# Repacking the tile layout so two batches share the partitions as halves, with row-tiled matmuls and the residual add spread over three engines

A Trainium2 kernel in raw Bass, reviewed for correctness before it was run.

## The reference

~~~python
import numpy as np
import jax
import jax.numpy as jnp
def _softmax(x, axis=-1):
    return jax.nn.softmax(x, axis=axis)
def _gelu(x):
    return jax.nn.gelu(x, approximate=True)
def _silu(x):
    return jax.nn.silu(x)
def _sigmoid(x):
    return jax.nn.sigmoid(x)
def _layernorm(x, axis=-1, eps=1e-05):
    m = jnp.mean(x, axis=axis, keepdims=True)
    v = jnp.var(x, axis=axis, keepdims=True)
    return (x - m) / jnp.sqrt(v + eps)
def _scatter_add(tgt, idx, src, axis=0):
    return tgt.at[idx].add(src)
def _segment_sum(src, seg, n):
    return jax.ops.segment_sum(src, seg, n)
kernel_name = 'mk_cond_resid_d1_seqx_r2_f87d8e'
def setup_inputs(seed: int=0):
    np.random.seed(seed)
    _w = jnp.asarray
    def _rec_inputs():
        import jax
        import jax.numpy as jnp
        _rk = jax.random.key(seed)
        x = -7.109e-05 + 0.9999 * jax.random.normal(jax.random.fold_in(_rk, 1), (128, 128, 1024), jnp.float32)
        _lenS = 128 - jax.random.randint(jax.random.fold_in(_rk, 7), (128,), 0, max(1, 128 // 4) + 1, jnp.int32)
        _lenS2 = 128 - jax.random.randint(jax.random.fold_in(_rk, 8), (128,), 0, max(1, 128 // 4) + 1, jnp.int32)
        itok_B_0_7 = jax.random.randint(jax.random.fold_in(_rk, 11), (128,), 0, 8, jnp.int32)
        return (x, itok_B_0_7)
    x, itok_B_0_7 = _rec_inputs()
    def _L0_cond_setup():
        import jax, jax.numpy as jnp
        import numpy as np
        B, C, D, T, N_SUBJECTS = (128, 128, 128, 1024, 8)
        key = jax.random.key(seed)
        kx, ks, kw = jax.random.split(key, 3)
        x = jax.random.normal(kx, (B, C, T), dtype=jnp.float32)
        subjects = jax.random.randint(ks, (B,), 0, N_SUBJECTS, dtype=jnp.int64)
        weights = jax.random.normal(kw, (N_SUBJECTS, C, D), dtype=jnp.float32) * (1.0 / C ** 0.5)
        return {'x': x, 'subjects': subjects, 'weights': weights}
    _L0_cond_all = _L0_cond_setup()
    _L0_cond_in = {k: v for k, v in _L0_cond_all.items() if k in ('weights',)}
    del _L0_cond_all
    return {'x': x, 'itok_B_0_7': itok_B_0_7, 'L0_cond_weights': _L0_cond_in['weights']}
def reference(x, itok_B_0_7, L0_cond_weights):
    import jax
    import jax.numpy as jnp
    def _L0_cond_ref(x, subjects, weights):
        import jax, jax.numpy as jnp
        import numpy as np
        B, C, D, T, N_SUBJECTS = (128, 128, 128, 1024, 8)
        w = weights[subjects]
        out = jnp.einsum('bct,bcd->bdt', x, w)
        return out
    x = x + _L0_cond_ref(x, itok_B_0_7, L0_cond_weights)
    return x
_drawn_inputs = setup_inputs
def setup_inputs(seed=0):
    import zlib
    import numpy as np
    out = dict(_drawn_inputs(seed))
    spreads = {}
    factors = {}
    for name, (base, spread) in spreads.items():
        noise = np.random.default_rng([zlib.crc32(name.encode()), seed]).standard_normal(out[name].shape)
        drawn = base * np.exp(spread * noise) if base else spread * noise
        out[name] = jnp.asarray(drawn.astype(out[name].dtype))
    for name, factor in factors.items():
        out[name] = (out[name] * factor).astype(out[name].dtype)
    return out
~~~

## The kernel before

This version passed the check below.

~~~python
import numpy as np
import concourse.bass as bass
from concourse import mybir
from contextlib import ExitStack
PSUM_BANK_COLS = 512
PSUM_BANKS = 8
DMA_INC = 16
PER_TILE = 2
SLOTS = 8
def subject_residual_kernel(nc, x, subjects, weights, out):
    f32, i32 = mybir.dt.float32, mybir.dt.int32
    B, C, T = x.shape
    S, _, D = weights.shape
    assert C == D == nc.NUM_PARTITIONS
    TILES = B // PER_TILE
    LAPS = TILES // SLOTS
    LAP_BATCHES = SLOTS * PER_TILE
    BANKS = T // PSUM_BANK_COLS
    PRODUCTS = PSUM_BANKS // (BANKS * PER_TILE)
    x_of_tile = x.rearrange("(n k) c t -> n c k t", k=PER_TILE)
    out_of_tile = out.rearrange("(n k) c t -> n c k t", k=PER_TILE)
    with ExitStack() as ctx:
        x_ring = ctx.enter_context(nc.sbuf_tensor("x_ring", [C, SLOTS, PER_TILE, T], f32))
        weight_bank = ctx.enter_context(nc.sbuf_tensor("weight_bank", [C, S, D], f32))
        weight_ring = ctx.enter_context(nc.sbuf_tensor("weight_ring", [C, LAP_BATCHES, D], f32))
        subject_row = ctx.enter_context(nc.sbuf_tensor("subject_row", [1, B], i32))
        product = [ctx.enter_context(nc.psum_tensor(f"product{i}", [D, PER_TILE, T], f32)) for i in range(PRODUCTS)]
        subjects_in = ctx.enter_context(nc.semaphore("subjects_in"))
        weights_in = ctx.enter_context(nc.semaphore("weights_in"))
        x_in = [ctx.enter_context(nc.semaphore(f"x_in{s}")) for s in range(SLOTS)]
        x_out = [ctx.enter_context(nc.semaphore(f"x_out{s}")) for s in range(SLOTS)]
        picked = ctx.enter_context(nc.semaphore("picked"))
        multiplied = ctx.enter_context(nc.semaphore("multiplied"))
        added = ctx.enter_context(nc.semaphore("added"))
        block = ctx.enter_context(nc.Block())
        @block.sync
        def _(sp):
            sp.dma_start(weight_bank[:, :, :], weights.rearrange("s c d -> c s d")).then_inc(weights_in, DMA_INC)
            for t in range(TILES):
                slot, lap = t % SLOTS, t // SLOTS
                if lap:
                    sp.wait_ge(x_out[slot], DMA_INC * lap)
                sp.dma_start(x_ring[:, slot, :, :], x_of_tile[t]).then_inc(x_in[slot], DMA_INC)
        @block.gpsimd
        def _(pool):
            pool.wait_ge(subjects_in, DMA_INC)
            pool.wait_ge(weights_in, DMA_INC)
            with pool.Fori(0, LAPS) as lap:
                for slot in range(SLOTS):
                    pool.wait_ge(multiplied, lap * SLOTS + (slot + 1))
                    for k in range(PER_TILE):
                        n = slot * PER_TILE + k
                        subject = pool.value_load(subject_row[0:1, bass.ds(lap * LAP_BATCHES + n, 1)],
                                                  min_val=0, max_val=S - 1)
                        copied = pool.tensor_copy(weight_ring[:, n, :], weight_bank[:, bass.ds(subject, 1), :])
                    copied.then_inc(picked, 1)
        @block.tensor
        def _(pe):
            pe.sem_inc(multiplied, SLOTS)
            with pe.Fori(0, LAPS) as lap:
                for slot in range(SLOTS):
                    pe.wait_ge(picked, lap * SLOTS + (slot + 1))
                    pe.wait_ge(added, lap * SLOTS + (slot + 1))
                    pe.wait_ge(x_in[slot], lap * DMA_INC + DMA_INC)
                    for k in range(PER_TILE):
                        for n in range(BANKS):
                            cols = slice(n * PSUM_BANK_COLS, (n + 1) * PSUM_BANK_COLS)
                            last = pe.matmul(product[slot % PRODUCTS][:, k, cols],
                                             weight_ring[:, slot * PER_TILE + k, :],
                                             x_ring[:, slot, k, cols], start=True, stop=True)
                    last.then_inc(multiplied, 1)
        @block.vector
        def _(dve):
            dve.sem_inc(added, PRODUCTS)
            for t in range(TILES):
                slot = t % SLOTS
                dve.wait_ge(multiplied, SLOTS + t + 1)
                dve.tensor_tensor(x_ring[:, slot, :, :], product[t % PRODUCTS][:, :, :], x_ring[:, slot, :, :],
                                  mybir.AluOpType.add).then_inc(added, 1)
        @block.scalar
        def _(act):
            act.dma_start(subject_row[0:1, :], subjects.rearrange("(one b) -> one b", one=1)).then_inc(subjects_in, DMA_INC)
            for t in range(TILES):
                slot = t % SLOTS
                act.wait_ge(added, PRODUCTS + t + 1)
                act.dma_start(out_of_tile[t], x_ring[:, slot, :, :]).then_inc(x_out[slot], DMA_INC)
            for slot in range(SLOTS):
                act.wait_ge(x_out[slot], DMA_INC * LAPS)
def kernel(x, itok_B_0_7, L0_cond_weights):
    import concourse.bacc as bacc
    from concourse.bass_utils import run_bass_kernel_spmd
    nc = bacc.Bacc("TRN2", target_bir_lowering=False, num_devices=1)
    arrays = {"x": np.ascontiguousarray(x), "subjects": np.ascontiguousarray(itok_B_0_7),
              "weights": np.ascontiguousarray(L0_cond_weights)}
    given = [nc.dram_tensor(name, a.shape, mybir.dt.from_np(a.dtype), kind="ExternalInput").ap()
             for name, a in arrays.items()]
    out = nc.dram_tensor("out", arrays["x"].shape, mybir.dt.float32, kind="ExternalOutput").ap()
    subject_residual_kernel(nc, *given, out)
    return run_bass_kernel_spmd(nc, [arrays], core_ids=[0]).results[0]["out"]
~~~

## The change

Each tile packs two batches into the 128 partitions, 64 partitions per batch with two adjacent channels per partition, so every load and store moves one 8 KiB contiguous run per partition. The product of each batch becomes two accumulating K=64 matmuls on its own half of the PE array, with weight columns permuted so that outputs land near their residual. The vector engine does three quarters of the residual add, and the scalar engine carries the last quarter across partitions for GpSimd to add. GpSimd picks weights four tiles ahead of its joins.

~~~diff
--- before.py
+++ after.py
@@ -2,91 +2,140 @@
 import concourse.bass as bass
 from concourse import mybir
 from contextlib import ExitStack
 PSUM_BANK_COLS = 512
-PSUM_BANKS = 8
 DMA_INC = 16
-PER_TILE = 2
 SLOTS = 8
+PICK_AHEAD = 4
+PRODUCTS = 2
 def subject_residual_kernel(nc, x, subjects, weights, out):
     f32, i32 = mybir.dt.float32, mybir.dt.int32
     B, C, T = x.shape
     S, _, D = weights.shape
     assert C == D == nc.NUM_PARTITIONS
-    TILES = B // PER_TILE
+    H, R = C // 2, 2
+    TILES = B // 2
     LAPS = TILES // SLOTS
-    LAP_BATCHES = SLOTS * PER_TILE
     BANKS = T // PSUM_BANK_COLS
-    PRODUCTS = PSUM_BANKS // (BANKS * PER_TILE)
-    x_of_tile = x.rearrange("(n k) c t -> n c k t", k=PER_TILE)
-    out_of_tile = out.rearrange("(n k) c t -> n c k t", k=PER_TILE)
+    LOW, HIGH = slice(0, H), slice(H, C)
+    add = mybir.AluOpType.add
+    x_of_tile = x.rearrange("(n a) (h r) t -> n (a h) (r t)", a=2, r=R)
+    out_of_tile = out.rearrange("(n a) (h r) t -> n (a h) (r t)", a=2, r=R)
     with ExitStack() as ctx:
-        x_ring = ctx.enter_context(nc.sbuf_tensor("x_ring", [C, SLOTS, PER_TILE, T], f32))
-        weight_bank = ctx.enter_context(nc.sbuf_tensor("weight_bank", [C, S, D], f32))
-        weight_ring = ctx.enter_context(nc.sbuf_tensor("weight_ring", [C, LAP_BATCHES, D], f32))
+        x_ring = ctx.enter_context(nc.sbuf_tensor("x_ring", [C, SLOTS, R, T], f32))
+        weight_halves = ctx.enter_context(nc.sbuf_tensor("weight_halves", [C, S // 2, R, D], f32))
+        weight_bank = ctx.enter_context(nc.sbuf_tensor("weight_bank", [C, S, R, D], f32))
+        weight_ring = ctx.enter_context(nc.sbuf_tensor("weight_ring", [C, SLOTS, R, D], f32))
+        crossed = ctx.enter_context(nc.sbuf_tensor("crossed", [C, 2, T], f32))
         subject_row = ctx.enter_context(nc.sbuf_tensor("subject_row", [1, B], i32))
-        product = [ctx.enter_context(nc.psum_tensor(f"product{i}", [D, PER_TILE, T], f32)) for i in range(PRODUCTS)]
+        product = [[ctx.enter_context(nc.psum_tensor(f"product{i}_{a}", [D, T], f32)) for a in range(2)]
+                   for i in range(PRODUCTS)]
         subjects_in = ctx.enter_context(nc.semaphore("subjects_in"))
         weights_in = ctx.enter_context(nc.semaphore("weights_in"))
+        bank_low = ctx.enter_context(nc.semaphore("bank_low"))
+        bank_high = ctx.enter_context(nc.semaphore("bank_high"))
         x_in = [ctx.enter_context(nc.semaphore(f"x_in{s}")) for s in range(SLOTS)]
         x_out = [ctx.enter_context(nc.semaphore(f"x_out{s}")) for s in range(SLOTS)]
         picked = ctx.enter_context(nc.semaphore("picked"))
         multiplied = ctx.enter_context(nc.semaphore("multiplied"))
-        added = ctx.enter_context(nc.semaphore("added"))
+        summed = ctx.enter_context(nc.semaphore("summed"))
+        copied = ctx.enter_context(nc.semaphore("copied"))
+        joined = ctx.enter_context(nc.semaphore("joined"))
         block = ctx.enter_context(nc.Block())
         @block.sync
         def _(sp):
-            sp.dma_start(weight_bank[:, :, :], weights.rearrange("s c d -> c s d")).then_inc(weights_in, DMA_INC)
+            sp.dma_start(weight_halves[:, :, :, :],
+                         weights.rearrange("(i a) (h r) d -> (a h) i (r d)", a=2, r=R)).then_inc(weights_in, DMA_INC)
             for t in range(TILES):
                 slot, lap = t % SLOTS, t // SLOTS
                 if lap:
                     sp.wait_ge(x_out[slot], DMA_INC * lap)
                 sp.dma_start(x_ring[:, slot, :, :], x_of_tile[t]).then_inc(x_in[slot], DMA_INC)
+        @block.vector
+        def _(dve):
+            dve.sem_inc(summed, PRODUCTS)
+            dve.wait_ge(weights_in, DMA_INC)
+            for i in range(S // 2):
+                for place, parity in ((0, 0), (1, 1)):
+                    cols = slice(place * H, (place + 1) * H)
+                    dve.tensor_copy(weight_bank[LOW, 2 * i, :, cols], weight_halves[LOW, i, :, parity::2])
+                    last = dve.tensor_copy(weight_bank[LOW, 2 * i + 1, :, cols], weight_halves[HIGH, i, :, parity::2])
+            last.then_inc(bank_low, 1)
+            with dve.Fori(0, LAPS) as lap:
+                for slot in range(SLOTS):
+                    low, high = product[slot % PRODUCTS]
+                    dve.wait_ge(multiplied, lap * SLOTS + (slot + 1))
+                    dve.tensor_tensor(x_ring[LOW, slot, 0, :], low[LOW, :], x_ring[LOW, slot, 0, :], add)
+                    dve.tensor_tensor(x_ring[HIGH, slot, 0, :], high[HIGH, :], x_ring[HIGH, slot, 0, :], add)
+                    dve.tensor_tensor(x_ring[LOW, slot, 1, :], low[HIGH, :], x_ring[LOW, slot, 1, :], add).then_inc(summed, 1)
+        @block.scalar
+        def _(act):
+            act.dma_start(subject_row[0:1, :], subjects.rearrange("(one b) -> one b", one=1)).then_inc(subjects_in, DMA_INC)
+            act.sem_inc(copied, PRODUCTS)
+            act.wait_ge(weights_in, DMA_INC)
+            for i in range(S // 2):
+                for place, parity in ((0, 1), (1, 0)):
+                    cols = slice(place * H, (place + 1) * H)
+                    act.copy(weight_bank[HIGH, 2 * i, :, cols], weight_halves[LOW, i, :, parity::2])
+                    last = act.copy(weight_bank[HIGH, 2 * i + 1, :, cols], weight_halves[HIGH, i, :, parity::2])
+            last.then_inc(bank_high, 1)
+            for t in range(TILES + 1):
+                if t < TILES:
+                    high = product[t % PRODUCTS][1]
+                    act.wait_ge(multiplied, t + 1)
+                    if t >= 2:
+                        act.wait_ge(joined, t - 1)
+                    act.copy(crossed[HIGH, t % 2, :], high[LOW, :]).then_inc(copied, 1)
+                if t:
+                    act.wait_ge(summed, PRODUCTS + t)
+                    act.wait_ge(joined, t)
+                    slot = (t - 1) % SLOTS
+                    act.dma_start(out_of_tile[t - 1], x_ring[:, slot, :, :]).then_inc(x_out[slot], DMA_INC)
+            for slot in range(SLOTS):
+                act.wait_ge(x_out[slot], DMA_INC * LAPS)
         @block.gpsimd
         def _(pool):
+            def pick(tile, slot):
+                for a, half in enumerate((LOW, HIGH)):
+                    subject = pool.value_load(subject_row[0:1, bass.ds(tile * 2 + a, 1)], min_val=0, max_val=S - 1)
+                    done = pool.tensor_copy(weight_ring[half, slot, :, :], weight_bank[half, bass.ds(subject, 1), :, :])
+                done.then_inc(picked, 1)
+            def join(tile, slot):
+                pool.wait_ge(copied, tile + (PRODUCTS + 1))
+                pool.tensor_tensor(x_ring[HIGH, slot, 1, :], crossed[HIGH, slot % 2, :], x_ring[HIGH, slot, 1, :],
+                                   add).then_inc(joined, 1)
             pool.wait_ge(subjects_in, DMA_INC)
-            pool.wait_ge(weights_in, DMA_INC)
-            with pool.Fori(0, LAPS) as lap:
-                for slot in range(SLOTS):
-                    pool.wait_ge(multiplied, lap * SLOTS + (slot + 1))
-                    for k in range(PER_TILE):
-                        n = slot * PER_TILE + k
-                        subject = pool.value_load(subject_row[0:1, bass.ds(lap * LAP_BATCHES + n, 1)],
-                                                  min_val=0, max_val=S - 1)
-                        copied = pool.tensor_copy(weight_ring[:, n, :], weight_bank[:, bass.ds(subject, 1), :])
-                    copied.then_inc(picked, 1)
+            pool.wait_ge(bank_low, 1)
+            pool.wait_ge(bank_high, 1)
+            for tile in range(PICK_AHEAD):
+                pick(tile, tile)
+            for tile in range(PICK_AHEAD):
+                join(tile, tile)
+                pick(tile + PICK_AHEAD, tile + PICK_AHEAD)
+            with pool.Fori(0, LAPS - 1) as lap:
+                for j in range(SLOTS):
+                    slot = (j + PICK_AHEAD) % SLOTS
+                    tile = lap * SLOTS + (j + PICK_AHEAD)
+                    join(tile, slot)
+                    pick(tile + PICK_AHEAD, (slot + PICK_AHEAD) % SLOTS)
+            for tile in range(TILES - PICK_AHEAD, TILES):
+                join(tile, tile % SLOTS)
         @block.tensor
         def _(pe):
-            pe.sem_inc(multiplied, SLOTS)
             with pe.Fori(0, LAPS) as lap:
                 for slot in range(SLOTS):
                     pe.wait_ge(picked, lap * SLOTS + (slot + 1))
-                    pe.wait_ge(added, lap * SLOTS + (slot + 1))
+                    pe.wait_ge(summed, lap * SLOTS + (slot + 1))
+                    pe.wait_ge(copied, lap * SLOTS + (slot + 1))
                     pe.wait_ge(x_in[slot], lap * DMA_INC + DMA_INC)
-                    for k in range(PER_TILE):
-                        for n in range(BANKS):
-                            cols = slice(n * PSUM_BANK_COLS, (n + 1) * PSUM_BANK_COLS)
-                            last = pe.matmul(product[slot % PRODUCTS][:, k, cols],
-                                             weight_ring[:, slot * PER_TILE + k, :],
-                                             x_ring[:, slot, k, cols], start=True, stop=True)
+                    for n in range(BANKS):
+                        cols = slice(n * PSUM_BANK_COLS, (n + 1) * PSUM_BANK_COLS)
+                        for r in range(R):
+                            for a, half in enumerate((LOW, HIGH)):
+                                last = pe.matmul(product[slot % PRODUCTS][a][:, cols], weight_ring[half, slot, r, :],
+                                                 x_ring[half, slot, r, cols], start=r == 0, stop=r == R - 1,
+                                                 tile_position=(a * H, 0))
                     last.then_inc(multiplied, 1)
-        @block.vector
-        def _(dve):
-            dve.sem_inc(added, PRODUCTS)
-            for t in range(TILES):
-                slot = t % SLOTS
-                dve.wait_ge(multiplied, SLOTS + t + 1)
-                dve.tensor_tensor(x_ring[:, slot, :, :], product[t % PRODUCTS][:, :, :], x_ring[:, slot, :, :],
-                                  mybir.AluOpType.add).then_inc(added, 1)
-        @block.scalar
-        def _(act):
-            act.dma_start(subject_row[0:1, :], subjects.rearrange("(one b) -> one b", one=1)).then_inc(subjects_in, DMA_INC)
-            for t in range(TILES):
-                slot = t % SLOTS
-                act.wait_ge(added, PRODUCTS + t + 1)
-                act.dma_start(out_of_tile[t], x_ring[:, slot, :, :]).then_inc(x_out[slot], DMA_INC)
-            for slot in range(SLOTS):
-                act.wait_ge(x_out[slot], DMA_INC * LAPS)
 def kernel(x, itok_B_0_7, L0_cond_weights):
     import concourse.bacc as bacc
     from concourse.bass_utils import run_bass_kernel_spmd
     nc = bacc.Bacc("TRN2", target_bir_lowering=False, num_devices=1)
~~~

## The check

The check is the build for the chip, then a run in the instruction-level simulator with its race detector on. The run must end, and the outputs must be finite and agree with the reference within bounds. The ways it can end:

A. it passes
B. a data race: two accesses to the same memory (SBUF, PSUM or DRAM) that nothing orders, a PSUM bank conflict among them
C. a semaphore race: a wait that different increments can meet, or an increment or clear that is not ordered with a wait and can change what the wait sees
D. deadlock or hang: instructions wait on each other for ever, whether the build finds the cycle, the simulator stops, or the run times out
E. NaN or inf turns up in an output or on the way
F. wrong values: finite, but they differ from the reference by more than the check allows
G. a read of memory that was never written or still holds another tile's data, or an access out of bounds
H. the build refuses the kernel: no space, an operand or instruction that the hardware rules do not allow, or a check of the builder such as low-precision accumulation
I. the chip stops the program with an error

## The review, before the run

**Layout.** In `"(n a) (h r) t -> n (a h) (r t)"`, a has stride 131072 and h has stride 2048 with count 64, so (a h) merges. Partition a·64+h holds batch 2n+a, channels 2h and 2h+1. The weights merge likewise (16384 = 64·256).

**Column permutation.** For LOW, even d go to product rows 0–63 and odd d to rows 64–127. For HIGH it is the reverse.
- `low[LOW]` → (a=0, r=0), `high[HIGH]` → (a=1, r=0) and `low[HIGH]` → (a=0, r=1) all match.
- `crossed[HIGH]`, copied from `high[LOW]`, → (a=1, r=1) matches.
- `weight_bank` rows 2i and 2i+1 come from the LOW and HIGH halves of `weight_halves`, which is right for both destinations.

**Space.** SBUF use is about 92.5 KiB per partition. The four products are 4 KiB each and fill exactly eight PSUM banks.

**Accumulation.** Each (a, n) group owns a whole bank, with `start=r == 0` and `stop=r == R - 1`. The interleaved groups a=0 and a=1 sit in different banks, so neither clears the other's bits and the two row tiles never share a bank.

**Product reuse.** Tile t waits for `summed` and `copied` ≥ t+1. Both start at 2, so tile t−2 has been read by DVE and ACT. `summed` rides on the third add, after the other two on the same in-order engine.

**weight_ring.** `pick(T)` follows `join(T-4)`. That join waits for `copied` ≥ T−1, so tile T−4 is copied and PE has finished it. The slot's old user is T−8, so it is free. Picks cover 0–3, 4–7 and 8–63; joins cover 0–3, 4–59 and 60–63. Slots agree: (j+4)%8 for the join, j for the pick. The largest subject index is (48+11+4)·2+1 = 127.

**crossed.** ACT waits for `joined` ≥ t−1 before writing `t % 2`, so join t−2 is done. Slot parity equals tile parity.

**x_ring.** PE waits for `x_in`. DVE follows through `multiplied`, and Pool through `copied` after `multiplied`. DVE and Pool write disjoint rectangles. The store of tile t−1 waits for `summed` ≥ 2+t and `joined` ≥ t, which are the exact counts. The reload waits for `x_out`.

**Deadlock.** ACT at t needs PE tile t. That needs pick t (after join t−4), tile t−2 summed and copied, and the store of tile t−8 issued at ACT step t−7. All are earlier, and the tail step `t == TILES` stores tile 63.

**Semaphores.** Each counter has one producing engine. The `sem_inc` seeds follow the pattern of the old `added`. No two DMAs on one slot semaphore are in flight together.

**Uninitialised data.** Only the HIGH half of `crossed` is read, and it is always written first. All of `weight_bank` is filled before `bank_low` and `bank_high`.

**Least trusted place.** DVE reads `high[HIGH, :]` while ACT reads `high[LOW, :]`. These are the same two banks, and nothing orders the reads. The quadrants differ: 2–3 for DVE, 0–1 for ACT. The Trainium skill's "PSUM — Partial Sum Buffer" says engines collide per bank and 32-partition quadrant, and that different quadrants of one bank ran clean. A checker that works by whole bank would object.

**Build rules.**
- `low[HIGH, :]` with `x_ring[LOW, ...]` starts its inputs at partitions 64 and 0. One is in PSUM, and the skill's "VectorE: DVE Perf Modes" page describes the refusal as comparing the SBUF inputs.
- Pool's two SBUF inputs both start at 64.
- `tile_position=(a * H, 0)` agrees with the operand and output start partitions.
- The DMA sides have different ranks, [128,2,1024] against [128,2048], with equal counts and order. A strict shape check in the builder would refuse this. The old `tensor_copy` already accepted [128,128] against [128,1,128], which shows leniency for that instruction only.

**Numerics.** Everything stays fp32, and splitting K into two accumulated halves changes only rounding.

A 66%, B 14%, C 1%, D 3%, E 1%, F 3%, G 1%, H 10%, I 1%

Forecast: A

## The result

The version passed the check. It also gave the right result on a Trainium2 chip.

## Why

No variant with a part left out was run, so the ordering below is read from the code. The pass and the right chip result agree with it.

**Two engines on one product.** DVE reads `high[HIGH, :]` while ACT copies `high[LOW, :]`, and no semaphore orders those two reads. They share the two banks of the second product but use partitions 64–127 and 0–63, so no 32-partition quadrant is common. Had both readers used one half of one product without a wait, they could have met in bank and quadrant (not run).

**PE against the readers.** `pe.wait_ge(summed, lap * SLOTS + (slot + 1))` and the same wait on `copied` start from seeds of 2. Tile 2 needs 3, so one real increment each, and tile 0 is then both summed and copied. Seeds of 3 would let PE overwrite a product that is still being read (not run).

**Accumulation.** Each half `a` has its own product tensor, and each `n` fills one bank. `start=r == 0` therefore clears only its own group. With both halves in one bank, the second start would clear the first group's bits, and two row tiles could write one bank together (not run).

**Column order.** DVE fills the LOW weights with `((0, 0), (1, 1))` and ACT fills the HIGH weights with `((0, 1), (1, 0))`. For the second batch, odd channels land in product rows 0–63 and even channels in rows 64–127. `high[HIGH, :]` thus meets residual row r=0, and the crossed copy meets r=1. Using one parity order for both would give finite wrong values (not run).

**`crossed`.** Before the copy for tile t, ACT waits for `joined` to reach t − 1, which means joins 0 to t − 2 are done. Join t − 2 is the last earlier user of buffer `t % 2`. Join reads `slot % 2`, and eight slots keep the parity equal. From tile 2 on, the store in step t − 1 has already made ACT wait for `joined` at t − 1, so this wait repeats an order that holds without it; with both waits one join lower, ACT could overwrite the buffer under a reader (not run).

**`weight_ring`.** `pick(T)` follows `join(T − 4)` on Pool. That join waits for `copied` at T − 1, of which 2 is seed, so tiles up to T − 4 have left PE. The slot's old user is T − 8.

**Stores.** The store of tile t − 1 waits for `summed` at 2 + t and `joined` at t, so both the DVE part and the Pool part are in. The loop runs `TILES + 1` steps. Without the last step, `x_out[7]` would stop at 112 and the closing wait for 128 would never be met (not run).

**Progress.** In Pool's code, pick of tile t stands after join of t − 4 and before join of t. PE waits for that pick; the join before it waits only for an earlier copy. Placing pick t after join t would leave Pool waiting for a copy that needs that same pick (not run).

**Build.** The build accepted DMA sides of [128, 2, 1024] and [128, 2048], and the DVE add with its PSUM input at partition 64 and its SBUF input at 0.

**Not settled.** `picked` is raised only by the HIGH copy. The GPSIMD Engine Reference of the Trainium skill says an instruction completes when all eight cores are done, idle ones answering with a dummy request, and the TensorE page calls each core's queue strict FIFO. That suggests the increment also covers the LOW copy. The reported correct chip result fits this but does not prove it.

## On a chip

A simulator pass leaves open whether the overlapping DVE and ACT reads of one product, and the single `picked` increment over two copies, behave on silicon; the skill pages on PSUM and GPSIMD describe both mechanisms. The reported chip run gave the right result, but nothing shown says how often it was run or which overlaps occurred.

## The review in hindsight

The forecast was right. The deciding step was "The quadrants differ: 2–3 for DVE, 0–1 for ACT", which took the one unordered pair on a PSUM bank and judged it by bank and quadrant rather than by bank alone. The counts for `weight_ring`, `crossed` and the last store closed those routes with numbers.

The two worries kept open, a checker working by whole bank and a strict DMA shape check, did not come true: the pair passed and the build took the differing ranks.

There is one real gap. "Each counter has one producing engine" says who raises a counter, not whether the raise covers all the work before it. `done.then_inc(picked, 1)` sits on the second of two Pool copies. The review relied on in-order completion for DVE's third add and said nothing of the same reliance on Pool, where the engine is eight cores. The conclusion survives, but that step was not argued.

## What to carry to other kernels

When a change splits partitions into halves and gives the halves to different engines, check every unordered pair on a PSUM bank by 32-partition quadrant, and give row tiles that run side by side separate banks. Recount each seeded semaphore for its first real user and for its last trip. Where one increment stands for several instructions, ask what makes the earlier ones complete by then, above all on GpSimd, where different cores may hold them.
